# A change to a kernel

A Trainium2 kernel in raw Bass. Each change is traced through the code before it is run; then its result is given, and at the end why.

## The inputs

From the reference program:

~~~python
kernel_name = 'mk_adj_ffn_d1_adj_r2_300630'
_drawn_inputs = setup_inputs
def setup_inputs(seed: int=0):
    np.random.seed(seed)
    _w = jnp.asarray
    def _rec_inputs():
        import jax
        import jax.numpy as jnp
        _gk = jax.random.key(seed)
        x = -0.0002928 + 1 * jax.random.normal(jax.random.fold_in(_gk, 1), (64, 128, 128), jnp.float32)
        _a = jax.random.bernoulli(jax.random.fold_in(_gk, 2), 0.0625, (64, 128, 128))
        adj = _a.astype(jnp.int32)
        return (x, adj)
    x, adj = _rec_inputs()
    def _L0_gnn_setup():
        import jax, jax.numpy as jnp
        import numpy as np
        NEG_INF = -9000000000000000.0
        ALPHA = 0.2
        key = jax.random.key(seed)
        k1, k2, k3, k4 = jax.random.split(key, 4)
        B, N, Fin, Fout = (8, 1024, 128, 128)
        h = jax.random.normal(k1, (B, N, Fin), dtype=jnp.float32)
        adj = jax.random.randint(k2, (B, N, N), 0, 2, dtype=jnp.int32)
        W = jax.random.normal(k3, (Fin, Fout), dtype=jnp.float32) * 0.05
        a = jax.random.normal(k4, (2 * Fout, 1), dtype=jnp.float32) * 0.05
        return {'h': h, 'adj': adj, 'W': W, 'a': a}
    _L0_gnn_all = _L0_gnn_setup()
    _L0_gnn_in = {k: v for k, v in _L0_gnn_all.items() if k in ('W', 'a')}
    del _L0_gnn_all
    def _L0_ffn_setup():
        import jax, jax.numpy as jnp
        import numpy as np
        B, T, D, H, E = (16, 2048, 128, 256, 8)
        key = jax.random.key(seed)
        ks = jax.random.split(key, 5)
        x = jax.random.normal(ks[0], (B, T, D), dtype=jnp.float32)
        gate_w = jax.random.normal(ks[1], (D, E), dtype=jnp.float32) * 0.02
        gate_b = jnp.zeros((E,), dtype=jnp.float32)
        W1 = jax.random.normal(ks[2], (E, D, H), dtype=jnp.float32) * 0.02
        b1 = jnp.zeros((E, H), dtype=jnp.float32)
        W2 = jax.random.normal(ks[3], (E, H, D), dtype=jnp.float32) * 0.02
        b2 = jnp.zeros((E, D), dtype=jnp.float32)
        return {'x': x, 'gate_w': gate_w, 'gate_b': gate_b, 'W1': W1, 'b1': b1, 'W2': W2, 'b2': b2}
    _L0_ffn_all = _L0_ffn_setup()
    _L0_ffn_in = {k: v for k, v in _L0_ffn_all.items() if k in ('gate_w', 'gate_b', 'W1', 'b1', 'W2', 'b2')}
    del _L0_ffn_all
    return {'x': x, 'adj': adj, 'L0_gnn_W': _L0_gnn_in['W'], 'L0_gnn_a': _L0_gnn_in['a'], 'L0_ffn_gate_w': _L0_ffn_in['gate_w'], 'L0_ffn_gate_b': _L0_ffn_in['gate_b'], 'L0_ffn_W1': _L0_ffn_in['W1'], 'L0_ffn_b1': _L0_ffn_in['b1'], 'L0_ffn_W2': _L0_ffn_in['W2'], 'L0_ffn_b2': _L0_ffn_in['b2']}
def setup_inputs(seed=0):
    import zlib
    import numpy as np
    out = dict(_drawn_inputs(seed))
    spreads = {'L0_ffn_gate_b': (0.0, 0.49), 'L0_ffn_b1': (0.0, 0.8), 'L0_ffn_b2': (0.0, 0.365)}
    factors = {'L0_ffn_gate_w': 2.783, 'L0_ffn_W1': 6.515, 'L0_ffn_W2': 5.918}
    for name, (base, spread) in spreads.items():
        noise = np.random.default_rng([zlib.crc32(name.encode()), seed]).standard_normal(out[name].shape)
        drawn = base * np.exp(spread * noise) if base else spread * noise
        out[name] = jnp.asarray(drawn.astype(out[name].dtype))
    for name, factor in factors.items():
        out[name] = (out[name] * factor).astype(out[name].dtype)
    return out
~~~

## The kernel

This version passes the check below. Parts that the changes do not touch are left out, as marked.

~~~python
from contextlib import ExitStack
import concourse.bass as bass
from concourse import mybir
F32 = mybir.dt.float32
F32R = mybir.dt.float32r
BF16 = mybir.dt.bfloat16
I32 = mybir.dt.int32
ALU = mybir.AluOpType
ACT = mybir.ActivationFunctionType
AX_X = mybir.AxisListType.X
P = 128
GB = 8
E = 8
HC = 2
NC = E * (E - 1) // 2
REGION = 64 * P
NT = 64
NU = 2 * NT + NC - 1
LATE = NC
UP = 160
AHEAD = 6
WORDS = UP // 2
WE = P + 8 + 2 + 8
WK = P + 8 + 2
SHIFT, RSTD, CW, TOK = P, P + 1, P + 2, P + 2 + E
ROW = TOK + 1
B1 = HC * P
W2C = B1 + HC
B2C = W2C + HC * P
WCOLS = B2C + P
XR = 24
WR = 8
HR = 4
XN = 4
ABSENT = -1000.0
XA = 4
XS = 6
TF = 128
FIELD = TF * E
WORD_MAX = ((E - 1) * TF + NT) * FIELD + NT * E + E - 1
HALF_MASK = -(2.0 ** 52)
SLOPE = 0.2
XB = 5
WB = 3
BOUNDED = "a word of the table holds two tiles (0 to 64) and two experts (0 to 7), a field each"
EPS = 1e-5
def build(nc, x, adj, W, a, gate_w, gate_b, W1, b1, W2, b2, out, sorted_rows):
    NG = x.shape[0] // GB
    N_GRAPHS = x.shape[0]
    x_v = x.rearrange("(i g) n d -> i n g d", g=GB)
    adj_v = adj.rearrange("(i g) n m -> i n g m", g=GB)
    out_v = out.rearrange("g n d -> (g n) d")
    with ExitStack() as ctx:
        def sb(name, shape, dt=F32):
            return ctx.enter_context(nc.sbuf_tensor(name, shape, dt))
        def sem(name):
            return ctx.enter_context(nc.semaphore(name))
        wh_ps = ctx.enter_context(nc.psum_tensor("wh_ps", [P, 3, 512], F32))
        at_ps = ctx.enter_context(nc.psum_tensor("at_ps", [P, 3, 512], F32))
        q_ps = ctx.enter_context(nc.psum_tensor("q_ps", [P, 1024], F32))
        ident = sb("ident", [P, P])
        mask_diag = sb("mask_diag", [P, P], BF16)
        mask_rows = sb("mask_rows", [32, P], BF16)
        ones_bf = sb("ones_bf", [P, 512], BF16)
        earlier = sb("earlier", [P, P], BF16)
        selector_raw = sb("selector_raw", [32, 2 * GB, P])
# ... lines 67 to 99 left out
        unit_w = sb("unit_w", [P, WR, W2C])
        unit_x = sb("unit_x", [P, XS, P])
        xnT = sb("xnT", [P, NT + 1, P])
        xin = xnT[:, 1:1 + XB * GB, :].rearrange("n (b g) d -> n b g d", g=GB)
        adj_sb = sb("adj_sb", [P, 2, GB * P], I32)
        mask = sb("mask", [P, 2, GB * P], BF16)
        bn = sb("bn", [P, 2 * GB, 6])
# ... lines 107 to 111 left out
        rstd_start = sb("rstd_start", [P, 4, GB])
        xT = sb("xT", [P, GB, P])
        wh = sb("wh", [P, WB, GB, WK + 1])
        x_gate = sb("x_gate", [P, N_GRAPHS, E])
        s_cols = sb("s_cols", [P, 2, 2, GB], F32R)
        s_rows = sb("s_rows", [32, P], F32R)
        scores = sb("scores", [P, GB * P])
        lrelu = sb("lrelu", [P, GB * P])
        less_max = sb("less_max", [P, GB])
        probs = sb("probs", [P, GB, P])
        probsT = sb("probsT", [P, GB, P])
        rowinv = sb("rowinv", [P, GB])
        rows = sb("rows", [P, N_GRAPHS + 1, ROW])
        logits = sb("logits", [P, N_GRAPHS, E])
        r_exp = sb("r_exp", [P, GB, E])
        key = sb("key", [P, GB, E])
        top = sb("top", [P, GB, E])
        key2 = sb("key2", [P, GB, E])
        top2 = sb("top2", [P, GB, E])
        weight = sb("weight", [P, GB, E])
        small = sb("small", [P, 16, GB])
        chosen = sb("chosen", [P, GB + 1, NC], BF16)
        rank = sb("rank", [P, 2, GB + 1, NC])
        slot = sb("slot", [P, GB, NC])
        pos_f = sb("pos_f", [P, GB])
        pos = sb("pos", [P, N_GRAPHS], I32)
        count = sb("count", [P, NC])
        cum = sb("cum", [P, 2, NC])
        before = sb("before", [P, NC])
        skip = sb("skip", [P, NC])
        passed = sb("passed", [P, 16, NC])
        row_f = sb("row_f", [P, 16])
        row_of = sb("row_of", [P, NT], I32)
        bounds = sb("bounds", [P, 2])
        until = sb("until", [P, NC])
# ... lines 147 to 157 left out
        hid = sb("hid", [P, HR, HC, P])
# ... lines 159 to 198 left out
        rows_sorted = sem("rows_sorted")
# ... lines 200 to 207 left out
        xnT_ready = sem("xnT_ready")
        unit_ready = sem("unit_ready")
        up_done = sem("up_done")
        hid_ready = sem("hid_ready")
        down_done = sem("down_done")
        o_added = sem("o_added")
        o_stored = sem("o_stored")
        LS = 4
        LN = 4
        RT = 20
        PL = 3
        def bank(ps, g):
            return ps[:, g // 3, :], g % 3
        def expert_in(word, k):
            return within(word >> 17 if k == 0 else word & (E - 1), E - 1)
        def tile_in(word, k):
            return within((word >> (10 if k == 0 else 3)) & (TF - 1), NT)
        def within(value, most):
            return nc.s_assert_within(value, 0, most, skip_runtime_bounds_check_because=BOUNDED)
        block = ctx.enter_context(nc.Block())
        @block.sync
        def _(sp):
            def load_x(g):
                if g >= XB:
                    sp.wait_ge(x1_ready, g - XB + 1)
                sp.dma_start(xin[:, g % XB, :, :], x_v[g]).then_inc(x_loaded[g % XB], 16)
            def load_adj(g):
                if g >= 2:
                    sp.wait_ge(mask_ready, g - 1)
                sp.dma_start(adj_sb[:, g % 2, :].rearrange("n (g m) -> n g m", g=GB), adj_v[g])\
                    .then_inc(adj_loaded[g % 2], 16)
            load_x(0)
            sp.dma_start(w_raw[:, :], W).then_inc(gnn_loaded, 16)
            sp.dma_start(gate_raw[:, :], gate_w).then_inc(gnn_loaded, 16)
            sp.dma_start(gate_a[:, E:E + 1], a[0:P, :]).then_inc(gnn_loaded, 16)
            sp.dma_start(gate_a[:, E + 1:E + 2], a[P:2 * P, :]).then_inc(gnn_loaded, 16)
            sp.dma_start(b1_rows[:, :], b1.rearrange("e (c p) -> (e c) p", c=HC)).then_inc(gnn_loaded, 16)
            load_adj(0)
            load_x(1)
            load_adj(1)
            load_x(2)
            sp.dma_start(gb_row[:, :], gate_b.rearrange("(o e) -> o e", o=1).broadcast_to([P, E])).then_inc(gb_loaded, 16)
            sp.dma_start(experts[:, :, 0:B1], W1.rearrange("e d h -> d e h")).then_inc(experts_loaded, 16)
            w2_v = W2.rearrange("e (c p) d -> c p e d", c=HC)
            for c in range(HC):
                sp.dma_start(experts[:, :, W2C + c * P:W2C + (c + 1) * P], w2_v[c]).then_inc(experts_loaded, 16)
            b2_v = b2.rearrange("(o e) d -> o e d", o=1)
            sp.wait_ge(filled, 2)
            for k in range(3):
                sp.dma_start(b2_raw[32 * k:32 * k + 1, :, :], b2_v).then_inc(b2_loaded, 16)
            load_x(3)
            load_x(4)
            for g in range(2, NG):
                load_adj(g)
                if g + 3 < NG:
                    load_x(g + 3)
            sp.wait_ge(o_stored, 16 * NT)
        @block.gpsimd
        def _(pool):
            def rstd_of_start(g):
                pool.wait_ge(start_step, LS * g + LS)
                nc.gpsimd.tensor_tensor(rstd_start[:, g, :], stat_start[:, 4, :], minus_half[:, 0:GB], ALU.pow)\
                    .then_inc(rstd_start_ready, 1)
# ... lines 271 to 291 left out
            nc.gpsimd.iota(region_i[:, :], pattern=[[REGION, NC]], base=0, channel_multiplier=0)
            nc.gpsimd.iota(rows[:, 1:N_GRAPHS + 1, TOK].bitcast(I32), pattern=[[P, N_GRAPHS]], base=0, channel_multiplier=1)
            nc.gpsimd.iota(part_i[:, :], pattern=[[0, 1]], base=0, channel_multiplier=1)
            nc.gpsimd.iota(slot_i[:, :], pattern=[[P, NT]], base=0, channel_multiplier=1)
            nc.gpsimd.iota(unit_i[:, :], pattern=[[1, UP]], base=int(ABSENT), channel_multiplier=0)
            for hi in range(2, E + 1):
                n = hi - 1
                at = n * (hi - 2) // 2
                rising = hi % 2 == 1
                nc.gpsimd.memset(pair[:, 0, at:at + n], float(E - hi))
                nc.gpsimd.iota(class_i[:, at:at + n], pattern=[[1 if rising else -1, n]],
                               base=at if rising else at + n - 1, channel_multiplier=0)
                nc.gpsimd.iota(first_i[:, at:at + n], pattern=[[-1 if rising else 1, n]],
                               base=E - 1 if rising else E - n, channel_multiplier=0).then_inc(consts, 1)
            pool.wait_ge(consts, 13)
            nc.gpsimd.tensor_copy(place[:, :], place_i[:, :])
            nc.gpsimd.tensor_copy(class_no[:, :], class_i[:, :])
            nc.gpsimd.tensor_copy(region[:, :], region_i[:, :])
            nc.gpsimd.tensor_copy(pair[:, 1, :], first_i[:, :])
            nc.gpsimd.tensor_copy(part[:, :], part_i[:, :]).then_inc(consts, 1)
            def sort_rows(first, last):
                for t in range(first, last):
                    nc.gpsimd.indirect_dma_start(
                        out=sorted_rows, out_offset=bass.IndirectOffsetOnAxis(ap=pos[:, t:t + 1], axis=0),
                        in_=rows[:, t + 1, :], in_offset=None).then_inc(rows_sorted, 16)
            def rstd_of(i):
                w = GB if i + 4 >= NG else 2 * GB
                pool.wait_ge(ln_step, LN * i + LN)
                if i >= 2:
                    pool.wait_ge(wh_ready, min(i + 3, NG))
                nc.gpsimd.tensor_tensor(rstd[:, i % 2, 0:w], stat[:, 5, 0:w], minus_half[:, 0:w], ALU.pow)\
                    .then_inc(rstd_ready, 1)
            for g in range(1, 4):
                rstd_of_start(g)
            for i in range(NG):
                if i >= 2:
                    pool.wait_ge(place_step, PL * (i - 1))
                    sort_rows((i - 2) * GB, (i - 2) * GB + 4)
                rstd_of(i)
                if i >= 2:
                    sort_rows((i - 2) * GB + 4, (i - 1) * GB)
            for i in range(NG - 2, NG):
                pool.wait_ge(place_step, PL * (i + 1))
                sort_rows(i * GB, (i + 1) * GB)
            def load_tile(q):
                if q % 16 == 0:
                    pool.wait_ge(rows_known, q // 16 + 1)
                if q >= XR:
                    pool.wait_ge(xn_ready, q - XR + 1)
                nc.gpsimd.indirect_dma_start(
                    out=rows[:, q + 1, :].bitcast(I32), out_offset=None, in_=sorted_rows.bitcast(I32),
                    in_offset=bass.IndirectOffsetOnAxis(ap=row_of[:, q:q + 1], axis=0)).then_inc(tile_loaded[q % XR], 16)
            def store_tile(q):
                pool.wait_ge(o_added, min(2 * q + LATE + 1, NU))
                nc.gpsimd.indirect_dma_start(
                    out=out_v, out_offset=bass.IndirectOffsetOnAxis(ap=rows[:, q + 1, TOK:TOK + 1].bitcast(I32), axis=0),
                    in_=rows[:, q + 1, 0:P], in_offset=None).then_inc(o_stored, 16)
            pool.wait_ge(rows_sorted, 16 * N_GRAPHS)
            first_store = 22
            stored = 0
            for q in range(NT):
                load_tile(q)
                if q >= first_store and (q - first_store) % 2 == 1:
                    store_tile(stored)
                    stored += 1
            for q in range(stored, NT):
                store_tile(q)
        @block.scalar
        def _(act):
            def make_mask(g):
                act.wait_ge(adj_loaded[g % 2], 16 * (g // 2) + 16)
                if g >= 2:
                    act.wait_ge(scores_done, 2 * (g - 1))
                nc.scalar.activation(mask[:, g % 2, :], adj_sb[:, g % 2, :], ACT.Sign, bias=half_col[:, :], scale=-1.0)\
                    .then_inc(mask_ready, 1)
            def copy_xT(g, h):
                act.wait_ge(xT_done, 2 * g + h + 1)
                if g >= 1:
                    act.wait_ge(wh_done, g)
                nc.scalar.activation(xT[:, 4 * h:4 * h + 4, :].rearrange("d g n -> d (g n)"), q_ps[:, h * 512:(h + 1) * 512],
                                     ACT.Copy).then_inc(xT_ready, 1)
            def copy_wh(g):
                act.wait_ge(wh_done, g + 1)
                if g < 4:
                    act.wait_ge(rstd_start_ready, g + 1)
                    by = rstd_start[:, g, :]
                else:
                    act.wait_ge(rstd_ready, g - 3)
                    by = rstd[:, g % 2, GB:2 * GB]
                if g >= WB:
                    act.wait_ge(attn_done, 3 * (g - WB + 1))
                if g == 0:
                    act.wait_ge(consts, 14)
                for k in range(GB):
                    src, o = bank(wh_ps, k)
# ... lines 387 to 392 left out
            def copy_s(g):
                act.wait_ge(s_done, g + 1)
                if g >= 1:
                    act.wait_ge(scores_done, 2 * g)
                nc.scalar.activation(s_rows[:, :], q_ps[0:32, 0:P], ACT.Copy).then_inc(s_ready, 1)
            def copy_scores(g, h):
                act.wait_ge(scores_done, 2 * g + h + 1)
                if g >= 1:
                    act.wait_ge(lrelu_ready, 2 * (g - 1) + h + 1)
                nc.scalar.activation(scores[:, h * 512:(h + 1) * 512], q_ps[:, h * 512:(h + 1) * 512], ACT.Copy)\
                    .then_inc(scores_copied, 1)
            def exp(g):
                if g >= 1:
                    act.wait_ge(probsT_done, 2 * g)
                for k in range(GB):
                    if k % 4 == 0:
                        act.wait_ge(max_ready, 2 * g + 1 + k // 4)
                    last = nc.scalar.activation(probs[:, k, :], lrelu[:, k * P:(k + 1) * P], ACT.Exp,
                                                bias=less_max[:, k:k + 1])
                    if k % 4 == 3:
                        last.then_inc(exp_ready, 1)
            def copy_probsT(g, h):
                act.wait_ge(probsT_done, 2 * g + h + 1)
                if g >= 1 and h == 0:
                    act.wait_ge(attn_done, 3 * g)
                nc.scalar.activation(probsT[:, 4 * h:4 * h + 4, :].rearrange("m g n -> m (g n)"),
                                     q_ps[:, h * 512:(h + 1) * 512], ACT.Copy).then_inc(probsT_ready, 1)
            def exp_router(g):
                act.wait_ge(router_step, RT * g + 5)
                nc.scalar.activation(r_exp[:, :, :], logits[:, g * GB:(g + 1) * GB, :], ACT.Exp).then_inc(router_exp, 1)
            def copy_rank(g):
                act.wait_ge(rank_done, g + 1)
                if g >= 2:
                    act.wait_ge(place_step, PL * (g - 1))
                nc.scalar.activation(rank[:, g % 2, :, :].rearrange("n g c -> n (g c)"), q_ps[:, 0:(GB + 1) * NC], ACT.Copy)\
                    .then_inc(rank_ready, 1)
            act.wait_ge(setup_pe, 2)
            nc.scalar.activation(w_ext[:, 0:P], wh_ps[:, 0, 0:P], ACT.Copy)
            nc.scalar.activation(wT[:, :], wh_ps[:, 0, P:2 * P], ACT.Copy)
            nc.scalar.activation(w_ext[:, WK:WE], wh_ps[:, 0, 2 * P:2 * P + E], ACT.Copy)
            nc.scalar.activation(gate_a[:, 0:E], wh_ps[:, 0, 2 * P:2 * P + E], ACT.Copy).then_inc(setup_act, 1)
            act.wait_ge(setup_pe, 3)
            nc.scalar.activation(w_ext[:, P:WK], wh_ps[:, 1, 0:E + 2], ACT.Copy).then_inc(setup_act, 1)
            nc.scalar.activation(experts[:, :, B1:B1 + HC],
                                 wh_ps[:, 1, 16:16 + E * HC].rearrange("p (e c) -> p e c", e=E), ACT.Copy)\
# ... lines 438 to 467 left out
                    copy_rank(i - 2)
                if i >= 1:
                    exp_router(i - 1)
                if i + 3 < NG:
                    copy_xT(i + 3, 0)
                    copy_xT(i + 3, 1)
                if i + 2 < NG:
                    make_mask(i + 2)
            copy_rank(NG - 2)
            exp_router(NG - 1)
            copy_rank(NG - 1)
            def gelu(n):
                act.wait_ge(up_done, n + 1)
                if n >= HR:
                    act.wait_ge(down_done, n - HR + 1)
                for c in range(HC):
                    last = nc.scalar.activation(hid[:, n % HR, c, :], wh_ps[:, n % 3, c * P:(c + 1) * P], ACT.Gelu,
                                                bias=unit_w[:, n % WR, B1 + c:B1 + c + 1])
                last.then_inc(hid_ready, 1)
            def normalise(q):
                act.wait_ge(tile_loaded[q % XR], 16 * (q // XR) + 16)
                if q >= XN:
                    act.wait_ge(xnT_done, q - XN + 1)
                t = rows[:, q + 1, :]
                nc.scalar.activation(xn[:, q % XN, :], t[:, 0:P], ACT.Identity, bias=t[:, SHIFT:SHIFT + 1],
                                     scale=t[:, RSTD:RSTD + 1]).then_inc(xn_ready, 1)
            def copy_xnT(q):
                act.wait_ge(xnT_done, q + 1)
                nc.scalar.activation(xnT[:, q + 1, :], q_ps[:, (q % 2) * 512:(q % 2) * 512 + P], ACT.Copy)\
                    .then_inc(xnT_ready, 1)
            for q in range(5):
                normalise(q)
                if q >= 2:
                    copy_xnT(q - 2)
            for n in range(NU):
                gelu(n)
                if n % 2 == 0:
                    if n // 2 + 3 < NT:
                        copy_xnT(n // 2 + 3)
                    if n // 2 + 5 < NT:
                        normalise(n // 2 + 5)
        @block.vector
        def _(dve):
            def stats_at_start(g):
                dve.wait_ge(x_loaded[g], 16)
                for k in range(GB):
                    last = nc.vector.bn_stats(bn_start[:, g, k, :], xin[:, g, k, :])
                last.then_inc(start_step, 1)
                if g >= 1:
                    dve.wait_ge(rstd_start_ready, g)
# ... lines 518 to 529 left out
            def split_s(g):
                dve.wait_ge(wh_ready, g + 1)
                if g >= 1:
                    dve.wait_ge(s_done, g)
                cols = wh[:, g % WB, :, P + E:P + E + 2].rearrange("n g w -> n w g")
                nc.vector.tensor_copy(s_cols[:, 0, :, :], cols).then_inc(split_step, 1)
                dve.wait_ge(split_step, 2 * g + 1)
                nc.vector.tensor_tensor(s_cols[:, 1, :, :], cols, s_cols[:, 0, :, :].bitcast(F32), ALU.subtract)\
                    .then_inc(split_step, 1)
            def leaky(g, h):
                cols = slice(h * 512, (h + 1) * 512)
                dve.wait_ge(scores_copied, 2 * g + h + 1)
                if g >= 1:
                    dve.wait_ge(exp_ready, 2 * (g - 1) + h + 1)
                nc.vector.scalar_tensor_tensor(out=lrelu[:, cols], in0=scores[:, cols], scalar=SLOPE, in1=scores[:, cols],
                                               op0=ALU.mult, op1=ALU.max).then_inc(lrelu_ready, 1)
            def row_max(g, h):
                dve.wait_ge(lrelu_ready, 2 * g + h + 1)
                nc.vector.tensor_reduce(less_max[:, 4 * h:4 * h + 4],
                                        lrelu[:, h * 512:(h + 1) * 512].rearrange("n (g m) -> n g m", g=4), AX_X, ALU.max,
                                        negate=True).then_inc(max_ready, 1)
            def softmax_shift(g):
                leaky(g, 0)
                leaky(g, 1)
                row_max(g, 0)
                row_max(g, 1)
            def row_sums(g, b):
                n = 3 if b < 2 else 2
                dve.wait_ge(attn_done, 3 * g + b + 1)
                nc.vector.reciprocal(rowinv[:, 3 * b:3 * b + n],
                                     at_ps[:, b, 0:n * (WK + 1)].rearrange("n (k c) -> n k c", k=n)[:, :, WK])\
                    .then_inc(rowinv_ready, 1)
            def x1(g, k):
                if k % 3 == 0:
                    dve.wait_ge(rowinv_ready, 3 * g + k // 3 + 1)
                src, o = bank(at_ps, k)
                last = nc.vector.scalar_tensor_tensor(
                    out=rows[:, 1 + g * GB + k, 0:P], in0=src[:, o * (WK + 1):o * (WK + 1) + P],
                    scalar=rowinv[:, k:k + 1], in1=xin[:, g % XB, k, :], op0=ALU.mult, op1=ALU.add)
                if k == GB - 1:
                    last.then_inc(x1_ready, 1)
            def gates(g):
                first = g * GB
                nc.vector.tensor_tensor(logits[:, first:first + 6, :].rearrange("n (b k) e -> n b k e", b=2),
                                        at_ps[:, 0:2, 0:3 * (WK + 1)].rearrange("n b (k c) -> n b k c", k=3)[:, :, :, P:P + E],
                                        rowinv[:, 0:6].rearrange("n (b k) -> n b k", b=2)[:, :, :, None]
                                        .broadcast_to([P, 2, 3, E]), ALU.mult)
                nc.vector.tensor_tensor(logits[:, first + 6:first + 8, :],
                                        at_ps[:, 2, 0:2 * (WK + 1)].rearrange("n (k c) -> n k c", k=2)[:, :, P:P + E],
                                        rowinv[:, 6:8, None].broadcast_to([P, 2, E]), ALU.mult).then_inc(logits_ready, 1)
            def of_x1(i, k):
                if k == 0:
                    dve.wait_ge(x1_ready, i + 1)
                last = nc.vector.bn_stats(bn[:, k, :], rows[:, 1 + i * GB + k, 0:P])
                if k == GB - 1 and i + 4 >= NG:
                    last.then_inc(ln_step, 1)
            def of_x(i, k):
                g = i + 4
                if k == 0:
                    dve.wait_ge(x_loaded[g % XB], 16 * (g // XB) + 16)
                last = nc.vector.bn_stats(bn[:, GB + k, :], xin[:, g % XB, k, :])
                if k == GB - 1:
                    last.then_inc(ln_step, 1)
            def norms(i):
                w = GB if i + 4 >= NG else 2 * GB
# ... lines 595 to 612 left out
            def over_e(t):
                return t[:, :, None].broadcast_to([P, GB, E])
            def of(t, g):
                return t[:, g * GB:(g + 1) * GB]
            def step(g, n):
                dve.wait_ge(router_step, RT * g + n)
            def gate_sum(g):
                dve.wait_ge(rstd_ready, g + 1)
                dve.wait_ge(logits_ready, g + 1)
                by = rstd[:, g % 2, 0:GB]
                nc.vector.tensor_tensor(rows[:, 1 + g * GB:1 + (g + 1) * GB, SHIFT:RSTD + 1], minus_mean[:, :, :],
                                        by[:, :, None].broadcast_to([P, GB, 2]), ALU.mult)
                nc.vector.tensor_tensor(of(logits, g), of(logits, g), of(x_gate, g), ALU.add).then_inc(router_step, 1)
            def gate_scale(g):
                step(g, 1)
                nc.vector.tensor_tensor(of(logits, g), of(logits, g), over_e(rstd[:, g % 2, 0:GB]), ALU.mult)\
                    .then_inc(router_step, 1)
            def gate_bias(g):
                step(g, 2)
                nc.vector.tensor_tensor(of(logits, g), of(logits, g), gb_row[:, None, :].broadcast_to([P, GB, E]), ALU.add)\
                    .then_inc(router_step, 1)
            def gate_max(g):
                step(g, 3)
                nc.vector.tensor_reduce(m1, of(logits, g), AX_X, ALU.max).then_inc(router_step, 1)
            def gate_shift(g):
                step(g, 4)
                nc.vector.tensor_tensor(of(logits, g), of(logits, g), over_e(m1), ALU.subtract).then_inc(router_step, 1)
            def first_keys(g):
                step(g, 5)
                nc.vector.scalar_tensor_tensor(out=kk, in0=of(logits, g), scalar=0.0, in1=places, op0=ALU.is_ge, op1=ALU.mult)\
                    .then_inc(router_step, 1)
            def first_place(g):
                step(g, 6)
                nc.vector.tensor_reduce(k1, kk, AX_X, ALU.max).then_inc(router_step, 1)
            def first_is(g):
                step(g, 7)
                nc.vector.tensor_tensor(tt, places, over_e(k1), ALU.is_equal).then_inc(router_step, 1)
            def exp_total(g):
                dve.wait_ge(router_exp, g + 1)
                nc.vector.tensor_reduce(total, ex, AX_X, ALU.add).then_inc(router_step, 1)
            def others(g):
                step(g, 9)
                nc.vector.scalar_tensor_tensor(out=kk, in0=tt, scalar=-2.0, in1=ex, op0=ALU.mult, op1=ALU.add)
                nc.vector.reciprocal(p1, total).then_inc(router_step, 1)
            def second_max(g):
                step(g, 10)
                nc.vector.tensor_reduce(e2, kk, AX_X, ALU.max).then_inc(router_step, 1)
            def second_is(g):
                step(g, 11)
                nc.vector.tensor_tensor(kk2, kk, over_e(e2), ALU.is_ge).then_inc(router_step, 1)
            def second_keys(g):
                step(g, 12)
                nc.vector.tensor_tensor(kk2, kk2, places, ALU.mult)
                nc.vector.tensor_tensor(ww, ex, over_e(p1), ALU.mult).then_inc(router_step, 1)
            def second_place(g):
                step(g, 13)
                nc.vector.tensor_reduce(k2, kk2, AX_X, ALU.max).then_inc(router_step, 1)
            def pair_order(g):
                step(g, 14)
                nc.vector.tensor_tensor(hi, k1, k2, ALU.max)
                nc.vector.tensor_tensor(lo, k1, k2, ALU.min)
                nc.vector.tensor_tensor(tt2, places, over_e(k2), ALU.is_equal).then_inc(router_step, 1)
            def pair_sides(g):
                step(g, 15)
                nc.vector.scalar_tensor_tensor(out=tri, in0=hi, scalar=-3.0, in1=hi, op0=ALU.add, op1=ALU.mult)
                nc.vector.tensor_tensor(tt2, tt2, tt, ALU.add).then_inc(router_step, 1)
            def pair_class(g):
                step(g, 16)
                nc.vector.scalar_tensor_tensor(out=cls, in0=tri, scalar=0.5, in1=lo, op0=ALU.mult, op1=ALU.add)\
                    .then_inc(router_step, 1)
                nc.vector.tensor_tensor(rows[:, 1 + g * GB:1 + (g + 1) * GB, CW:CW + E], tt2, ww, ALU.mult)\
                    .then_inc(router_step, 1)
            def pair_chosen(g):
                step(g, 18)
                nc.vector.tensor_tensor(chosen[:, 0:GB, :], class_no[:, None, :].broadcast_to([P, GB, NC]),
                                        cls[:, :, None].broadcast_to([P, GB, NC]), ALU.is_equal).then_inc(router_step, 2)
            def slots(g):
                dve.wait_ge(rank_ready, g + 1)
                nc.vector.tensor_tensor(slot[:, :, :], rank[:, g % 2, 0:GB, :], chosen[:, 0:GB, :], ALU.mult)\
                    .then_inc(place_step, 1)
            def sum_slots(g):
                dve.wait_ge(place_step, PL * g + 1)
                nc.vector.tensor_reduce(pos_f[:, :], slot[:, :, :], AX_X, ALU.add).then_inc(place_step, 1)
            def store_slots(g):
                dve.wait_ge(place_step, PL * g + 2)
                nc.vector.tensor_copy(pos[:, g * GB:(g + 1) * GB], pos_f[:, :]).then_inc(place_step, 1)
# ... lines 699 to 764 left out
            dve.wait_ge(consts, 2)
            nc.vector.tensor_scalar(centre[:, :], ident[:, :], -1.0 / P, None, ALU.add).then_inc(centre_ready, 1)
            stats_at_start(0)
            dve.wait_ge(consts, 14)
# ... lines 769 to 838 left out
            def table_wait(n):
                dve.wait_ge(table_step, n)
# ... lines 841 to 866 left out
            def find_rows(c):
# ... lines 868 to 870 left out
                nc.vector.tensor_tensor(passed[:, :, :], at[:, :, None].broadcast_to([P, 16, NC]),
                                        after[:, None, :].broadcast_to([P, 16, NC]), ALU.is_ge).then_inc(table_step, 1)
                table_wait(3 * c + 8)
                nc.vector.tensor_tensor(passed[:, :, :], passed[:, :, :], skip[:, None, :].broadcast_to([P, 16, NC]),
# ... lines 875 to 877 left out
                table_wait(3 * c + 10)
                nc.vector.tensor_tensor(row_of[:, 16 * c:16 * c + 16], at, row_f[:, :], ALU.add).then_inc(rows_known, 1)
            for c in range(4):
                find_rows(c)
# ... lines 882 to 895 left out
            table_wait(24)
            with nc.allow_low_precision("a count of experts, 8 at most"):
                nc.vector.tensor_reduce(used_total[:, :], used[:, :], AX_X, ALU.add).then_inc(table_step, 1)
            nc.vector.tensor_tensor(used_before[:, :, :], lower[:, :, :], used[:, None, :].broadcast_to([P, E, E]), ALU.mult)\
                .then_inc(table_step, 1)
            table_wait(26)
# ... lines 902 to 906 left out
            dve.wait_ge(starts_done, 1)
            nc.vector.tensor_tensor(unit_at[:, :], place_in[:, :], wh_ps[:, 2, 0:1].broadcast_to([P, E]), ALU.add)\
                .then_inc(table_step, 1)
            table_wait(29)
            nc.vector.tensor_tensor(units[:, :, :], unit_no[:, None, :].broadcast_to([P, E, UP]),
                                    unit_at[:, :, None].broadcast_to([P, E, UP]), ALU.is_equal).then_inc(table_step, 1)
            dve.wait_ge(table_done, 1)
            nc.vector.tensor_copy(odd_units[0:1, :], wh_ps[0:1, 1, 0:WORDS]).then_inc(table_step, 1)
            table_wait(31)
            nc.vector.scalar_tensor_tensor(out=table[0:1, :], in0=wh_ps[0:1, 0, 0:WORDS], scalar=float(FIELD),
                                           in1=odd_units[0:1, :], op0=ALU.mult, op1=ALU.add).then_inc(table_ready, 1)
            rows_flat = rows[:, :, :].rearrange("n t w -> n (t w)")
            def copy_weights(n, e):
                nc.vector.tensor_copy(unit_w[:, n % WR, :], experts[:, bass.ds(e, 1), 0:W2C]).then_inc(unit_ready, 1)
            def load_word(j):
                return nc.values_load(table[0:1, j:j + 1], engines=[mybir.EngineType.DVE], min_val=0, max_val=WORD_MAX,
                                      skip_runtime_bounds_check_because=BOUNDED)
            def copy_x(n, word):
                tile = tile_in(word, n % 2)
                dve.wait_ge(xnT_ready, min(n // 2 + 1, NT))
                nc.vector.tensor_copy(unit_x[:, n % XS, :], xnT[:, bass.ds(tile, 1), :]).then_inc(unit_ready, 1)
            def combine(n, word):
                tile = tile_in(word, n % 2)
                e = expert_in(word, n % 2)
                dve.wait_ge(down_done, n + 1)
                if n >= 1:
                    dve.wait_ge(o_added, n)
                o = rows[:, bass.ds(tile, 1), 0:P].rearrange("n o d -> n (o d)")
                nc.vector.scalar_tensor_tensor(out=o, in0=at_ps[:, n % 3, 0:P], scalar=rows_flat[:, bass.ds(tile * ROW + e + CW, 1)],
                                               in1=o, op0=ALU.mult, op1=ALU.add).then_inc(o_added, 1)
            dve.wait_ge(table_ready, 1)
            dve.wait_ge(setup_act, 3)
            dve.wait_ge(experts_loaded, 48)
            words = [load_word(j) for j in range(AHEAD // 2 + 1)]
            for n in range(AHEAD):
                copy_weights(n, expert_in(words[n // 2], n % 2))
            for n in range(XA):
                copy_x(n, words[n // 2])
            for j in range((NU + 1) // 2):
                n = 2 * j
                if n + AHEAD < NU:
                    copy_weights(n + AHEAD, expert_in(words[j + AHEAD // 2], 0))
                if n + XA < NU:
                    copy_x(n + XA, words[j + XA // 2])
                combine(n, words[j])
                if n + 1 + AHEAD < NU:
                    copy_weights(n + 1 + AHEAD, expert_in(words[j + AHEAD // 2], 1))
                if n + 2 + AHEAD < NU:
                    words.append(load_word(j + 1 + AHEAD // 2))
                if n + 1 + XA < NU:
                    copy_x(n + 1 + XA, words[j + XA // 2])
                if n + 1 < NU:
                    combine(n + 1, words[j])
        @block.tensor
        def _(pe):
            def keep_busy(count):
                for _ in range(count):
                    nc.tensor.matmul(q_ps[:, 0:512], ones_bf[:, 0:P], ones_bf[:, :], start=True, stop=True)
            pe.wait_ge(filled, 1)
            keep_busy(10)
            pe.wait_ge(centre_ready, 1)
            pe.wait_ge(gnn_loaded, 80)
            nc.tensor.matmul(wh_ps[:, 0, 0:P], centre[:, :], w_raw[:, :], start=True, stop=True)
            nc.tensor.matmul(wh_ps[:, 0, P:2 * P], w_raw[:, :], centre[:, :], start=True, stop=True).then_inc(setup_pe, 1)
            nc.tensor.matmul(wh_ps[:, 0, 2 * P:2 * P + E], centre[:, :], gate_raw[:, :], start=True, stop=True)\
                .then_inc(setup_pe, 1)
            nc.tensor.transpose(wh_ps[:, 1, 16:16 + E * HC], b1_rows[:, :], ident[0:E * HC, 0:E * HC])
            pe.wait_ge(setup_act, 1)
            nc.tensor.matmul(wh_ps[:, 1, 0:E + 2], wT[:, :], gate_a[:, :], start=True, stop=True).then_inc(setup_pe, 1)
            def turn_x(g):
                pe.wait_ge(x_loaded[g % XB], 16 * (g // XB) + 16)
                for h in range(2):
# ... lines 979 to 988 left out
                    for k in range(4 * h, 4 * h + 4):
                        last = nc.tensor.transpose(q_ps[:, k * P:(k + 1) * P], xin[:, g % XB, k, :], ident[:, :])
                    last.then_inc(xT_done, 1)
            def project(g):
                if g >= 1:
                    pe.wait_ge(wh_ready, g)
                else:
                    pe.wait_ge(setup_act, 3)
                for k in range(GB):
                    if k % 4 == 0:
                        pe.wait_ge(xT_ready, 2 * g + 1 + k // 4)
                    dst, o = bank(wh_ps, k)
                    last = nc.tensor.matmul(dst[:, o * WE:(o + 1) * WE], xT[:, k, :], w_ext[:, :], start=True, stop=True)
                last.then_inc(wh_done, 1)
            def score(g):
                pe.wait_ge(split_step, 2 * g + 2)
# ... lines 1005 to 1019 left out
                for h in range(2):
# ... lines 1021 to 1025 left out
                    for k in range(h * 4, (h + 1) * 4):
                        last = nc.tensor.matmul(q_ps[:, k * P:(k + 1) * P], selector[:, GB + k, :], s_rows[:, :],
                                                start=False, stop=(k % 4 == 3))
                    last.then_inc(scores_done, 1)
            def attend(g):
                for h in range(2):
# ... lines 1032 to 1034 left out
                    else:
                        pe.wait_ge(scores_copied, 2 * min(g + 1, NG - 1) + 1 + h)
                    for k in range(4 * h, 4 * h + 4):
                        last = nc.tensor.transpose(q_ps[:, k * P:(k + 1) * P], probs[:, k, :], ident[:, :])
                    last.then_inc(probsT_done, 1)
                if g >= 1:
                    pe.wait_ge(logits_ready, g)
                for h in range(2):
                    pe.wait_ge(probsT_ready, 2 * g + 1 + h)
                    for k in range(4 * h, 4 * h + 4):
# ... lines 1045 to 1047 left out
                        if k in (2, 5, 7):
                            last.then_inc(attn_done, 1)
            def count_ranks(g):
                pe.wait_ge(router_step, RT * (g + 1))
# ... lines 1052 to 1084 left out
            pe.wait_ge(table_step, 25)
            nc.tensor.matmul(wh_ps[:, 2, 0:1], earlier[:, :], used_total[:, :], start=True, stop=True).then_inc(starts_done, 1)
            pe.wait_ge(table_step, 30)
            for odd in range(2):
                for e in range(E):
                    nc.tensor.matmul(wh_ps[0:1, odd, 0:WORDS], value_cols[:, odd, E:E + 1], units[:, e, odd:UP:2], start=(e == 0),
                                     stop=False)
                for e in range(1, E):
                    last = nc.tensor.matmul(wh_ps[0:1, odd, 0:WORDS], value_cols[:, odd, e:e + 1], units[:, e, odd:UP:2],
                                            start=False, stop=(e == E - 1))
            last.then_inc(table_done, 1)
            experts_bf = experts[:, :, :].bitcast(BF16)
            def turn(q):
                pe.wait_ge(xn_ready, q + 1)
                if q >= 2:
                    pe.wait_ge(xnT_ready, q - 1)
                nc.tensor.transpose(q_ps[:, (q % 2) * 512:(q % 2) * 512 + P], xn[:, q % XN, :], ident[:, :]).then_inc(xnT_done, 1)
            def unit_copies(n):
                if n < XA:
                    return AHEAD + n + 1
                return n + 1 + min(n - XA + 1 + AHEAD, NU)
            def up(n):
                pe.wait_ge(unit_ready, unit_copies(n))
                if n >= 3:
                    pe.wait_ge(hid_ready, n - 2)
                for c in range(HC):
                    last = nc.tensor.matmul(wh_ps[:, n % 3, c * P:(c + 1) * P], unit_w[:, n % WR, c * P:(c + 1) * P],
                                            unit_x[:, n % XS, :], start=True, stop=True)
                last.then_inc(up_done, 1)
            def load_word(j):
                return nc.values_load(table[0:1, j:j + 1], engines=[mybir.EngineType.PE], min_val=0, max_val=WORD_MAX,
                                      skip_runtime_bounds_check_because=BOUNDED)
            def down(n, word):
                e = expert_in(word, n % 2)
                pe.wait_ge(hid_ready, n + 1)
                if n == 0:
                    pe.wait_ge(b2_step, 6)
                    pe.wait_ge(experts_loaded, 48)
                if n >= 3:
                    pe.wait_ge(o_added, n - 2)
                b2_rows = experts_bf[0:65, bass.ds(e, 1), 2 * B2C + 1:2 * WCOLS:2]
                nc.tensor.matmul(at_ps[:, n % 3, 0:P], ones_bf[0:65, 0:P], b2_rows, start=True, stop=False)
                for c in range(HC):
                    last = nc.tensor.matmul(at_ps[:, n % 3, 0:P], hid[:, n % HR, c, :],
                                            experts[:, bass.ds(e, 1), W2C + c * P:W2C + (c + 1) * P],
                                            start=False, stop=(c == HC - 1))
                last.then_inc(down_done, 1)
            for q in range(3):
                turn(q)
            pe.wait_ge(table_ready, 1)
            words = [load_word(j) for j in range(2)]
            up(0)
            up(1)
            for j in range((NU + 1) // 2):
                n = 2 * j
                if j + 3 < NT:
                    turn(j + 3)
                if n + 2 < NU:
                    up(n + 2)
                down(n, words[j])
                if n + 3 < NU:
                    up(n + 3)
                if n + 4 < NU:
                    words.append(load_word(j + 2))
                if n + 1 < NU:
                    down(n + 1, words[j])
_INS = ["x", "adj", "L0_gnn_W", "L0_gnn_a", "L0_ffn_gate_w", "L0_ffn_gate_b", "L0_ffn_W1", "L0_ffn_b1", "L0_ffn_W2",
        "L0_ffn_b2"]
def kernel(**inputs):
    import numpy as np
    import concourse.bacc as bacc
    from concourse.bass_utils import run_bass_kernel_spmd
    nc = bacc.Bacc("TRN2", target_bir_lowering=False, num_devices=1)
    arrays, args = {}, []
    for name in _INS:
        v = np.ascontiguousarray(inputs[name])
        arrays[f"in_{name}"] = v
        args.append(nc.dram_tensor(f"in_{name}", v.shape, mybir.dt.from_np(v.dtype), kind="ExternalInput").ap())
    out = nc.dram_tensor("out_x", inputs["x"].shape, F32, kind="ExternalOutput").ap()
    sorted_rows = nc.dram_tensor("sorted_rows", (NC * REGION, ROW), F32, kind="Internal").ap()
    build(nc, *args, out, sorted_rows)
    r = run_bass_kernel_spmd(nc, [arrays], core_ids=[0])
    return r.results[0]["out_x"]
~~~

## The check

Each version is built for the chip and then run in the instruction-level simulator with its race detector on. The run must end, and the outputs must be finite and agree with the reference within bounds. A version can fail by a data race, a semaphore race, a deadlock, NaN or inf, wrong values, a read of memory that it has not written, or a refusal by the build. The simulator fills memory that was never written with NaN and refuses most reads of bytes that still belong to an earlier tile.

## Change 1, to the kernel above

~~~diff
--- before.py
+++ after.py
@@ -24,6 +24,7 @@
 WK = P + 8 + 2
 SHIFT, RSTD, CW, TOK = P, P + 1, P + 2, P + 2 + E
 ROW = TOK + 1
+ROW_STEP = 144
 B1 = HC * P
 W2C = B1 + HC
 B2C = W2C + HC * P
@@ -121,7 +122,7 @@
         probs = sb("probs", [P, GB, P])
         probsT = sb("probsT", [P, GB, P])
         rowinv = sb("rowinv", [P, GB])
-        rows = sb("rows", [P, N_GRAPHS + 1, ROW])
+        rows = sb("rows", [P, N_GRAPHS + 1, ROW_STEP])
         logits = sb("logits", [P, N_GRAPHS, E])
         r_exp = sb("r_exp", [P, GB, E])
         key = sb("key", [P, GB, E])
@@ -220,8 +221,14 @@
             return ps[:, g // 3, :], g % 3
         def expert_in(word, k):
             return within(word >> 17 if k == 0 else word & (E - 1), E - 1)
-        def tile_in(word, k):
-            return within((word >> (10 if k == 0 else 3)) & (TF - 1), NT)
+        def tile_times(word, k, size):
+            if k == 0:
+                return within((word & ((TF - 1) * FIELD)) // 64 * (size * 64 // FIELD), NT * size)
+            return within((word & ((TF - 1) * E)) * (size // E), NT * size)
+        def of_unit(ps, n, width):
+            return ps[:, n // 2 % 3, n % 2 * width:(n % 2 + 1) * width]
+        def pair_end(n):
+            return min(n // 2 * 2 + 2, NU)
         def within(value, most):
             return nc.s_assert_within(value, 0, most, skip_runtime_bounds_check_because=BOUNDED)
         block = ctx.enter_context(nc.Block())
@@ -313,7 +320,7 @@
                 for t in range(first, last):
                     nc.gpsimd.indirect_dma_start(
                         out=sorted_rows, out_offset=bass.IndirectOffsetOnAxis(ap=pos[:, t:t + 1], axis=0),
-                        in_=rows[:, t + 1, :], in_offset=None).then_inc(rows_sorted, 16)
+                        in_=rows[:, t + 1, 0:ROW], in_offset=None).then_inc(rows_sorted, 16)
             def rstd_of(i):
                 w = GB if i + 4 >= NG else 2 * GB
                 pool.wait_ge(ln_step, LN * i + LN)
@@ -339,7 +346,7 @@
                 if q >= XR:
                     pool.wait_ge(xn_ready, q - XR + 1)
                 nc.gpsimd.indirect_dma_start(
-                    out=rows[:, q + 1, :].bitcast(I32), out_offset=None, in_=sorted_rows.bitcast(I32),
+                    out=rows[:, q + 1, 0:ROW].bitcast(I32), out_offset=None, in_=sorted_rows.bitcast(I32),
                     in_offset=bass.IndirectOffsetOnAxis(ap=row_of[:, q:q + 1], axis=0)).then_inc(tile_loaded[q % XR], 16)
             def store_tile(q):
                 pool.wait_ge(o_added, min(2 * q + LATE + 1, NU))
@@ -477,11 +484,11 @@
             exp_router(NG - 1)
             copy_rank(NG - 1)
             def gelu(n):
-                act.wait_ge(up_done, n + 1)
+                act.wait_ge(up_done, pair_end(n))
                 if n >= HR:
                     act.wait_ge(down_done, n - HR + 1)
                 for c in range(HC):
-                    last = nc.scalar.activation(hid[:, n % HR, c, :], wh_ps[:, n % 3, c * P:(c + 1) * P], ACT.Gelu,
+                    last = nc.scalar.activation(hid[:, n % HR, c, :], of_unit(wh_ps, n, HC * P)[:, c * P:(c + 1) * P], ACT.Gelu,
                                                 bias=unit_w[:, n % WR, B1 + c:B1 + c + 1])
                 last.then_inc(hid_ready, 1)
             def normalise(q):
@@ -501,7 +508,7 @@
                     copy_xnT(q - 2)
             for n in range(NU):
                 gelu(n)
-                if n % 2 == 0:
+                if n % 2 == 1:
                     if n // 2 + 3 < NT:
                         copy_xnT(n // 2 + 3)
                     if n // 2 + 5 < NT:
@@ -916,23 +923,24 @@
             nc.vector.scalar_tensor_tensor(out=table[0:1, :], in0=wh_ps[0:1, 0, 0:WORDS], scalar=float(FIELD),
                                            in1=odd_units[0:1, :], op0=ALU.mult, op1=ALU.add).then_inc(table_ready, 1)
             rows_flat = rows[:, :, :].rearrange("n t w -> n (t w)")
+            xnT_flat = xnT[:, :, :].rearrange("n t w -> n (t w)")
             def copy_weights(n, e):
                 nc.vector.tensor_copy(unit_w[:, n % WR, :], experts[:, bass.ds(e, 1), 0:W2C]).then_inc(unit_ready, 1)
             def load_word(j):
                 return nc.values_load(table[0:1, j:j + 1], engines=[mybir.EngineType.DVE], min_val=0, max_val=WORD_MAX,
                                       skip_runtime_bounds_check_because=BOUNDED)
             def copy_x(n, word):
-                tile = tile_in(word, n % 2)
+                at = tile_times(word, n % 2, P)
                 dve.wait_ge(xnT_ready, min(n // 2 + 1, NT))
-                nc.vector.tensor_copy(unit_x[:, n % XS, :], xnT[:, bass.ds(tile, 1), :]).then_inc(unit_ready, 1)
+                nc.vector.tensor_copy(unit_x[:, n % XS, :], xnT_flat[:, bass.ds(at, P)]).then_inc(unit_ready, 1)
             def combine(n, word):
-                tile = tile_in(word, n % 2)
+                at = tile_times(word, n % 2, ROW_STEP)
                 e = expert_in(word, n % 2)
-                dve.wait_ge(down_done, n + 1)
+                dve.wait_ge(down_done, pair_end(n))
                 if n >= 1:
                     dve.wait_ge(o_added, n)
-                o = rows[:, bass.ds(tile, 1), 0:P].rearrange("n o d -> n (o d)")
-                nc.vector.scalar_tensor_tensor(out=o, in0=at_ps[:, n % 3, 0:P], scalar=rows_flat[:, bass.ds(tile * ROW + e + CW, 1)],
+                o = rows_flat[:, bass.ds(at, P)]
+                nc.vector.scalar_tensor_tensor(out=o, in0=of_unit(at_ps, n, P), scalar=rows_flat[:, bass.ds(at + e + CW, 1)],
                                                in1=o, op0=ALU.mult, op1=ALU.add).then_inc(o_added, 1)
             dve.wait_ge(table_ready, 1)
             dve.wait_ge(setup_act, 3)
@@ -944,19 +952,16 @@
                 copy_x(n, words[n // 2])
             for j in range((NU + 1) // 2):
                 n = 2 * j
-                if n + AHEAD < NU:
-                    copy_weights(n + AHEAD, expert_in(words[j + AHEAD // 2], 0))
-                if n + XA < NU:
-                    copy_x(n + XA, words[j + XA // 2])
-                combine(n, words[j])
-                if n + 1 + AHEAD < NU:
-                    copy_weights(n + 1 + AHEAD, expert_in(words[j + AHEAD // 2], 1))
+                for k in range(2):
+                    if n + k + AHEAD < NU:
+                        copy_weights(n + k + AHEAD, expert_in(words[j + AHEAD // 2], k))
+                    if n + k + XA < NU:
+                        copy_x(n + k + XA, words[j + XA // 2])
                 if n + 2 + AHEAD < NU:
                     words.append(load_word(j + 1 + AHEAD // 2))
-                if n + 1 + XA < NU:
-                    copy_x(n + 1 + XA, words[j + XA // 2])
-                if n + 1 < NU:
-                    combine(n + 1, words[j])
+                for k in range(2):
+                    if n + k < NU:
+                        combine(n + k, words[j])
         @block.tensor
         def _(pe):
             def keep_busy(count):
@@ -1105,10 +1110,10 @@
                 return n + 1 + min(n - XA + 1 + AHEAD, NU)
             def up(n):
                 pe.wait_ge(unit_ready, unit_copies(n))
-                if n >= 3:
-                    pe.wait_ge(hid_ready, n - 2)
+                if n >= 6:
+                    pe.wait_ge(hid_ready, pair_end(n - 6))
                 for c in range(HC):
-                    last = nc.tensor.matmul(wh_ps[:, n % 3, c * P:(c + 1) * P], unit_w[:, n % WR, c * P:(c + 1) * P],
+                    last = nc.tensor.matmul(of_unit(wh_ps, n, HC * P)[:, c * P:(c + 1) * P], unit_w[:, n % WR, c * P:(c + 1) * P],
                                             unit_x[:, n % XS, :], start=True, stop=True)
                 last.then_inc(up_done, 1)
             def load_word(j):
@@ -1120,12 +1125,12 @@
                 if n == 0:
                     pe.wait_ge(b2_step, 6)
                     pe.wait_ge(experts_loaded, 48)
-                if n >= 3:
-                    pe.wait_ge(o_added, n - 2)
+                if n >= 6:
+                    pe.wait_ge(o_added, pair_end(n - 6))
                 b2_rows = experts_bf[0:65, bass.ds(e, 1), 2 * B2C + 1:2 * WCOLS:2]
-                nc.tensor.matmul(at_ps[:, n % 3, 0:P], ones_bf[0:65, 0:P], b2_rows, start=True, stop=False)
+                nc.tensor.matmul(of_unit(at_ps, n, P), ones_bf[0:65, 0:P], b2_rows, start=True, stop=False)
                 for c in range(HC):
-                    last = nc.tensor.matmul(at_ps[:, n % 3, 0:P], hid[:, n % HR, c, :],
+                    last = nc.tensor.matmul(of_unit(at_ps, n, P), hid[:, n % HR, c, :],
                                             experts[:, bass.ds(e, 1), W2C + c * P:W2C + (c + 1) * P],
                                             start=False, stop=(c == HC - 1))
                 last.then_inc(down_done, 1)
@@ -1139,15 +1144,14 @@
                 n = 2 * j
                 if j + 3 < NT:
                     turn(j + 3)
-                if n + 2 < NU:
-                    up(n + 2)
-                down(n, words[j])
-                if n + 3 < NU:
-                    up(n + 3)
+                for k in range(2, 4):
+                    if n + k < NU:
+                        up(n + k)
                 if n + 4 < NU:
                     words.append(load_word(j + 2))
-                if n + 1 < NU:
-                    down(n + 1, words[j])
+                for k in range(2):
+                    if n + k < NU:
+                        down(n + k, words[j])
 _INS = ["x", "adj", "L0_gnn_W", "L0_gnn_a", "L0_ffn_gate_w", "L0_ffn_gate_b", "L0_ffn_W1", "L0_ffn_b1", "L0_ffn_W2",
         "L0_ffn_b2"]
 def kernel(**inputs):
~~~

### Trace

1. Diff, in order.
 - `ROW_STEP = 144`; `rows` gets rows of 144 words instead of 139.
 - `tile_in` becomes `tile_times(word, k, size)`; `of_unit` and `pair_end` are new.
 - `sort_rows` and `load_tile` take columns `0:ROW`.
 - `gelu`: wait on `up_done` is `pair_end(n)`; source is `of_unit(wh_ps, n, 256)`.
 - ACT loop: `copy_xnT`/`normalise` follow odd n.
 - DVE: `xnT_flat`; `copy_x` and `combine` use flat offsets; `combine` waits on `down_done` for the pair and reads `of_unit(at_ps, n, P)`; both copy pairs precede both combines.
 - PE: `up` and `down` wait from n=6 and write `of_unit`; loop order is up, up, load, down, down.

2. Constants. ROW = 128+2+8+1 = 139, CW = 130, TOK = 138. NU = 128+28-1 = 155, so units run 0..154 and j runs 0..77. FIELD = 1024.

3. Does `tile_times` give the right offset? A word is (e0·128+t0)·1024 + t1·8 + e1. For k=0 the mask 127·1024 leaves t0·1024; `// 64` gives 16·t0. The factor is 8 for size 128 and 9 for size 144, so 128·t0 and 144·t0, exact. For k=1 the mask 1016 leaves 8·t1, times 16 or 18: 128·t1 and 144·t1. All values stay small integers in sequencer registers.

4. Bounds. `xnT_flat` has 65·128 = 8320 words; the largest slice ends at 8192+128 = 8320. `rows_flat` has 65·144 = 9360; the largest slice of o ends at 9344, and the scalar is at most 9216+7+130 = 9353. All are inside.

5. Stride of `rows`. Writers name columns: `0:P`, `SHIFT:RSTD + 1`, `CW:CW + E`, `TOK`. The scatter source is `0:ROW`, 139 wide, as `sorted_rows` is, and the gather destination likewise. Padding columns 139..143 are read by no printed line. Tile 0's fill lies in lines left out; combine reads there only columns 0..127 and 130..137, which were needed before as well. Growth is 65·5·4 = 1300 bytes per partition; several tensors are hidden, so no total can be formed.

6. PSUM fit of `of_unit`. For `wh_ps`, width 256: n=0 takes bank 0 columns 0..255, n=1 columns 256..511, n=2 bank 1. One bank is 512 fp32, filled exactly and never crossed. For `at_ps`, columns 0..127 or 128..255.

7. Does a `start=True` in a shared bank spoil a neighbour? The Trainium skill's PSUM page says that the flag clears the bits of the whole bank, not data. Each up matmul is a group of its own, so nothing later adds to it. down(0) is b2 (start), c=0, c=1 (stop); only then does down(1) start in the same bank. MATMULs start and complete in program order, so down(0) has finished accumulating, and its data remain.

8. Bank conflict on `wh_ps`? gelu(0) waits for `up_done` ≥ 2, so up(1) has ended before ACT reads bank 0. The next writer is up(6), waiting for `hid_ready` ≥ pair_end(0) = 2, after both gelus; up(7) also waits for 2. Middle: up(80), pair 40, bank 1, waits for pair_end(74) = 76; the last users of bank 1 are units 74 and 75. Last: up(154) waits for pair_end(148) = 150, and units 148 and 149 share its bank 2. For units 0..5 there is no wait, but PE has passed `table_ready`, incremented by the DVE instruction after its last table reads from `wh_ps`.

9. `at_ps`. combine(0) waits for `down_done` 2; down(6) waits for `o_added` 2; down(80) for 76; down(154) for 150. combine(154) waits for min(156,155) = 155, reachable. Units 0..5 follow the same `table_ready`, after the attention readers in DVE order. Each bank is read only between its pair's completion and the next pair's wait.

10. Order of DVE copies. Before: w6, x4, combine0, w7, x5, combine1. After: w6, x4, w7, x5, combine0, combine1. Copies keep their relative order, so `unit_copies` still counts: n=4 gives 5 + 7 = 12, namely six starting weights, w6 and x0..x4. n=5: 6+8 = 14, met by x5.

11. Are `unit_w` slots overwritten too early, now that w(2j+7) precedes combine(2j)? At j it lands on the slot of unit 2j-1. DVE has passed combine(2j-1), which waited for `down_done` 2j; down(2j-1) waited for `hid_ready` 2j, hence gelu(2j-1) has read its bias and its up has ended. For j=0 slots 6 and 7 are fresh. `unit_x` with six slots: x(2j+5) lands on 2j-1, covered by the same chain.

12. `hid`, four slots: gelu(n) still waits for down(n-4). Could this now block a pair? gelu(4) needs `up_done` 6 and `down_done` 1; PE at j=1 issues up(4), up(5), then down(2). down(0) was issued at j=0. No cycle.

13. Whole loop for a deadlock. PE at j needs x(2j+3), made by DVE at j-1, before combine(2j-2); fine. DVE at j needs copy_xnT(j+2) for x(2j+4). ACT makes it after gelu(2j-1), from turn(j+2) of PE's j-1. DVE has already waited for down(2j-1), so both precede it. j=1: copy_xnT(3), after gelu(1); turn(3) opens PE's j=0. turn(j+3) needs normalise(j+3) and copy_xnT(j+1); at j=2 those are normalise(5) and copy_xnT(3), both after gelu(1). PE has issued up(0), up(1) by then. normalise(m+5) waits for turn(m+1), already issued. No wait points forward.

14. Last trips. PE j=76 issues up(154) only; j=77 down(154). gelu(154) waits for `up_done` 155. The last copy_xnT(63) follows gelu(121), normalise(63) follows gelu(117); all tiles are covered.

15. Pool. store_tile(0) comes after load 23 and needs `o_added` 29, with combine(28) waiting for down(29); ACT needs tiles up to about 19 by then. Store s comes after load 23+2s and needs tiles near s+19, so the margin grows. The order of combines is unchanged, so `2 * q + LATE + 1` keeps its meaning.

16. Words. DVE starts with words 0..3 and appends j+4 until j=73 (154 < 155), reaching 77. PE starts with two and appends j+2 before the downs until j=75, reaching 77. Every index used exists.

17. Legality. `unit_x` [P,128] from a flat [P,128] slice, fp32, legal. combine has one PSUM tensor input, one SBUF tensor and a [P,1] scalar. The new register operations are a mask above 16 bits and `// 64`. The Trainium skill does not say how either is lowered; multiplication, shift and small masks were already used.

18. Consecutive combines to one row: `dve.wait_ge(o_added, n)` still stands between them, so read-after-write is ordered, with no gap created by making them adjacent.

19. Weighing. Bodies of attend, copy_wh, count_ranks, find_rows, norms, norms_and_second, rows_and_first, score, stats_at_start and turn_x are left out in part; none is judged. No race, cycle or wrong offset was found. The riskiest new access is the sharing of one `at_ps` bank by two units, closed by `dve.wait_ge(down_done, pair_end(n))` and `pe.wait_ge(o_added, pair_end(n - 6))`. What remains is the build's treatment of the new expressions and unseen users of `rows`. The forecast is a pass.

Verdict before the run: it passes the check (chance of passing: 88 in 100).

### Result

The version passed the check. It also gave the right result on a Trainium2 chip.

## Why change 1 passed

A near version failed with a data race:

~~~text
PsumBankConflict: PSUM bank conflict (core 0): Activation READ(wh_ps) and the earlier PE WRITE(wh_ps) both use PSUM bank 0, partitions 0-31, and nothing orders them: the earlier instruction is PE instruction #530 and engine Activation is only synchronized with PE instructions through #523.
Prior Instruction I-9944 :  PE Matmult out=[dt.float32@wh_ps_set+384:[[1536, 128], [1, 128]]] in=[dt.float32@unit_x_set+384:[[768, 128], [1, 128]], dt.float32@unit_w_set+902:[[2064, 128], [1, 128]]] start_tensor_calc=True stop_tensor_calc=True tile_size=(128, 128) tile_position=(0, 0)  update:S[up_done]++1
[cut]
~~~

From that version to this one:

~~~diff
--- before.py
+++ after.py
@@ -39,5 +39,4 @@
 TF = 128
 FIELD = TF * E
-PR = 6
 WORD_MAX = ((E - 1) * TF + NT) * FIELD + NT * E + E - 1
 HALF_MASK = -(2.0 ** 52)
@@ -228,6 +227,7 @@
             return within((word & ((TF - 1) * E)) * (size // E), NT * size)
         def of_unit(ps, n, width):
-            half = n // 3 % 2
-            return ps[:, n % 3, half * width:(half + 1) * width]
+            return ps[:, n // 2 % 3, n % 2 * width:(n % 2 + 1) * width]
+        def pair_end(n):
+            return min(n // 2 * 2 + 2, NU)
         def within(value, most):
             return nc.s_assert_within(value, 0, most, skip_runtime_bounds_check_because=BOUNDED)
@@ -485,5 +485,5 @@
             copy_rank(NG - 1)
             def gelu(n):
-                act.wait_ge(up_done, n + 1)
+                act.wait_ge(up_done, pair_end(n))
                 if n >= HR:
                     act.wait_ge(down_done, n - HR + 1)
@@ -937,5 +937,5 @@
                 at = tile_times(word, n % 2, ROW_STEP)
                 e = expert_in(word, n % 2)
-                dve.wait_ge(down_done, n + 1)
+                dve.wait_ge(down_done, pair_end(n))
                 if n >= 1:
                     dve.wait_ge(o_added, n)
@@ -1111,6 +1111,6 @@
             def up(n):
                 pe.wait_ge(unit_ready, unit_copies(n))
-                if n >= PR:
-                    pe.wait_ge(hid_ready, n - PR + 1)
+                if n >= 6:
+                    pe.wait_ge(hid_ready, pair_end(n - 6))
                 for c in range(HC):
                     last = nc.tensor.matmul(of_unit(wh_ps, n, HC * P)[:, c * P:(c + 1) * P], unit_w[:, n % WR, c * P:(c + 1) * P],
@@ -1126,6 +1126,6 @@
                     pe.wait_ge(b2_step, 6)
                     pe.wait_ge(experts_loaded, 48)
-                if n >= PR:
-                    pe.wait_ge(o_added, n - PR + 1)
+                if n >= 6:
+                    pe.wait_ge(o_added, pair_end(n - 6))
                 b2_rows = experts_bf[0:65, bass.ds(e, 1), 2 * B2C + 1:2 * WCOLS:2]
                 nc.tensor.matmul(of_unit(at_ps, n, P), ones_bf[0:65, 0:P], b2_rows, start=True, stop=False)
~~~

The likeliest break was ACT reading half of a `wh_ps` bank while PE writes the other half. Here units 0 and 1 share bank 0. `act.wait_ge(up_done, pair_end(n))` makes gelu(0) wait for 2, so both writes are complete. The next writer, up(6), waits for `hid_ready` ≥ `pair_end(0)` = 2, so both reads are over.

The near version used bank `n % 3` and half `n // 3 % 2`, which puts units 0 and 3 in bank 0. Its gelu waited for `n + 1`, and its up had no `hid_ready` wait before n = 6. The reported write is up(3), c=1: `wh_ps_set+384` is the second half's second block, `unit_x_set+384` is slot 3, and `unit_w_set+902` is 3·258+128. The reader is likely gelu(0), waiting only for `up_done` 1, while PE issued up(3) before down(0), after its `unit_ready` wait but with no wait for a gelu.

The rule is the PSUM page's and the message's: two engines must be ordered by bank and quadrant, even on disjoint columns. The same pattern in `at_ps` is kept safe by `dve.wait_ge(down_done, pair_end(n))` and `pe.wait_ge(o_added, pair_end(n - 6))`; no printed message shows that half failing (not run separately).

The trace in hindsight. The forecast was right. Step 8 decided it, and step 9 did the same for `at_ps`. One slip in step 8: `table_ready` is said to be incremented by "the DVE instruction after its last table reads"; the incrementing `scalar_tensor_tensor` itself reads `in0=wh_ps[0:1, 0, 0:WORDS]`, and its completion is signalled, so the order still holds. The recounted offsets (8320, 9344, 9353), waits (76, 150, 155), copy counts (12, 14) and last word 77 stand. The run settles step 17's doubt about the wide mask and `// 64` being built, and, for these inputs, step 5's doubt about unseen users of the wider `rows`. Step 9's attention readers rest partly on left-out lines.

To carry over. When two units are put into one PSUM bank, check that each reader waits for every write to that bank that can be in flight, and that the bank's next writer waits for all its readers, whatever columns they use.
